# A change to a kernel

A Trainium2 kernel in raw Bass. Each change is traced through the code before it is run; then its result is given, and at the end why.

## The inputs

From the reference program:

~~~python
kernel_name = 'mk_gps_d1_gnn_r8_19b7ab'
~~~

The reference program's inputs, by name, type and shape:

~~~text
x: float32 [2500, 256]
src: int32 [42500]
dst: int32 [42500]
edge_attr_18: float32 [42500, 18]
edge_attr_256: float32 [42500, 256]
edge_attr_54: float32 [42500, 54]
L0_gnn_w_f1a: float32 [54, 64]
L0_gnn_w_f1b: float32 [64, 256]
L0_gnn_w_f2a: float32 [18, 64]
L0_gnn_w_f2b: float32 [64, 256]
L0_gnn_c1_wl: float32 [256, 256]
L0_gnn_c1_bl: float32 [256]
L0_gnn_c1_wr: float32 [256, 256]
L0_gnn_c2_wl: float32 [256, 256]
L0_gnn_c2_bl: float32 [256]
L0_gnn_c2_wr: float32 [256, 256]
L0_gnn_lin1_w: float32 [256, 256]
L0_gnn_lin1_b: float32 [256]
L0_gnn_lin2_w: float32 [256, 256]
L0_gnn_lin2_b: float32 [256]
L0_gnn_cat_w: float32 [512, 256]
L0_gnn_cat_b: float32 [256]
L0_gnn_gn_w: float32 [256]
L0_gnn_gn_b: float32 [256]
L0_gnn_gn_ms: float32 [256]
L0_mix_wq: float32 [256, 256]
L0_mix_bq: float32 [256]
L0_mix_wk: float32 [256, 256]
L0_mix_bk: float32 [256]
L0_mix_wv: float32 [256, 256]
L0_mix_bv: float32 [256]
L0_mix_wo: float32 [256, 256]
L0_mix_bo: float32 [256]
L0_ffn_W_gat: float32 [256, 16]
L0_ffn_att_src: float32 [4, 4]
L0_ffn_att_dst: float32 [4, 4]
L0_ffn_b_gat: float32 [16]
L0_ffn_ln_gamma: float32 [16]
L0_ffn_ln_beta: float32 [16]
L0_ffn_W1: float32 [4, 256, 512]
L0_ffn_b1: float32 [4, 512]
L0_ffn_W2: float32 [4, 512, 256]
L0_ffn_b2: float32 [4, 256]
L0_ffn_edge_index: int32 [2, 131072]
~~~

## The kernel

This version passes the check below. Parts that the changes do not touch are left out, as marked.

~~~python
from contextlib import ExitStack
import numpy as np
import concourse.bass as bass
from concourse import mybir
ALU = mybir.AluOpType
ACT = mybir.ActivationFunctionType
F32 = mybir.dt.float32
BF16 = mybir.dt.bfloat16
I32 = mybir.dt.int32
F22 = mybir.dt.float32r
AX = mybir.AxisListType.X
RMAX = bass.bass_isa.ReduceOp.max
P = 128
N = 2500
C = 256
NB = 125
T = N // NB
NW = 500
NC = N // NW
# ... lines 20 to 25 left out
NWIN = NCH
# ... lines 27 to 31 left out
MIXER = 8 * NC
E2 = 131072
EC = E2 // P
HEADS, NEXP = 4, 4
HE = HEADS * NEXP
# ... lines 37 to 50 stand in the diff
HID = 512
HM = HID // P
HALF = NW // 2
MAGIC = 12582912.0
EPS = 1e-5
class Steps:
    def __init__(self, eng, sem):
        self.eng, self.sem, self.base, self.k = eng, sem, 0, 0
    def did(self, ins):
        ins.then_inc(self.sem, 1)
        self.k += 1
    def settle(self):
        self.eng.wait_ge(self.sem, self.base + self.k)
    def then(self, ins):
        self.did(ins)
        self.settle()
    def restart(self, base):
        self.base, self.k = base, 0
def build(nc, x, src, dst, ea54, ea256, edges, wf1aT, wf1b, wlrT, lin, catw, vecs,
          wkv, bkv, wq, wo, wgat, atts, attd, bgat, lng, lnb,
          w1, b1, w2, b2, out):
    with ExitStack() as ctx:
        def sb(name, shape, dt=F32):
            return ctx.enter_context(nc.sbuf_tensor(name, shape, dt))
        def sem(name):
            return ctx.enter_context(nc.semaphore(name))
        psum = ctx.enter_context(nc.psum_tensor("psum", [P, 8, 512], F32))
        bank = [psum[:, i, :] for i in range(8)]
# ... lines 79 to 84 stand in the diff
        xT = sb("xT", [P, 2, N])
        ident = sb("ident", [P, P])
        iota = sb("iota", [P, DW])
        hmask = sb("hmask", [P, P])
        both = sb("both_windows", [P, WIN])
# ... lines 90 to 101 left out
        b1c = sb("b1c", [P, NEXP * HM])
        fbias = sb("fbias", [P, 4])
        key_total = sb("key_total", [P, 2])
        srt = sb("srt", [P, 8])
        small = sb("small", [P, 2 * NWIN])
        ared = sb("ared", [P, 2 * NWIN])
        cellf = sb("cellf", [P, 8])
        celli = sb("celli", [P, 8], I32)
# ... lines 110 to 113 left out
        second_feature = sb("second_feature", [P, NW])
        digit_pairs = sb("digit_pairs", [P, RB, 2], BF16)
        cnt_upper = sb("cnt_upper", [P, CCOLS], BF16)
        cnt_lower = sb("cnt_lower", [P, CCOLS], BF16)
        srci = sb("srci", [P, IDX, CT], I32)
# ... lines 119 to 124 stand in the diff
        feat = [fraw[:, FT * P * i:FT * P * i + FT * P].rearrange("p (t e) -> p t e", t=FT) for i in range(2)]
        parts = sb("parts", [P, 2 * CH], F22)
        wf = sb("filter_weights", [P, C])
        TU = 2 * DH * TS + DW
        values = [parts[:, TU * i:TU * i + 2 * DH * TS].rearrange("p (k d v) -> p k d v", k=2, d=DH) for i in range(2)]
        digit = [parts[:, TU * i + 2 * DH * TS:TU * i + TU] for i in range(2)]
# ... lines 131 to 172 left out
        Y = cut(low, 0, T, NEXP, C)
# ... lines 174 to 198 left out
        tab = cut(high, o, T, 24); o += T * 24
        td = cut(high, o, T, TD); o += T * TD
# ... lines 201 to 212 left out
        own_exp = cut(high, o, T, HEADS); o += T * HEADS
        last_exp = cut(high, o, T, HEADS); o += T * HEADS
        last = cut(high, o, 24); o += 24
# ... lines 216 to 218 left out
        logit_ends = cut(high, o, 16); o += 16
        logit_ends_all = cut(high, o, 16); o += 16
# ... lines 221 to 260 left out
        waits_passed = sem("waits_passed")
# ... lines 262 to 292 left out
        reduced_over_partitions = sem("reduced_over_partitions")
# ... lines 294 to 321 left out
        sum_rows_ready = sem("sum_rows_ready")
        expert_weights_loaded = [sem(f"expert_weights_loaded{i}") for i in range(2)]
        gat_vectors_loaded = sem("gat_vectors_loaded")
        gat_weights_ready = sem("gat_weights_ready")
# ... lines 326 to 331 stand in the diff
        slow_vector_steps = sem("slow_vector_steps")
        slow_sources_ready = sem("slow_sources_ready")
        slow_sources_gathered = sem("slow_sources_gathered")
        slow_maxima_by_partition = sem("slow_maxima_by_partition")
# ... lines 336 to 338 left out
        last_source_loaded = sem("last_source_loaded")
# ... lines 340 to 349 left out
        hidden_ready = sem("hidden_ready")
        expert_multiplied = sem("expert_multiplied")
# ... lines 352 to 359 left out
        last_arguments = sem("last_arguments")
        last_functions = sem("last_functions")
# ... lines 362 to 368 left out
        def over(v, *shape):
            return v.unsqueeze(len(shape) - 1).broadcast_to(shape)
        @block.sync
        def _(sp):
# ... lines 373 to 396 left out
            npass = sp.value_load(celli[0:1, 0:1], min_val=1, max_val=N // WIN + 1)
            with sp.Fori(0, npass) as p:
                with sp.Fori(0, NCH // IDX) as i:
                    for j in range(IDX):
# ... lines 401 to 403 left out
                        ft = ea54[bass.ds(c, 1)].rearrange("o f t p -> (o f) t p")
# ... lines 405 to 410 left out
                        sp.dma_start(srci[:, a, :], src[bass.ds(c + AHEAD, 1)].rearrange("o p t -> (o p) t")
                                     ).then_inc(indices_loaded[a], 16)
                        sp.dma_start(gate[j % DEPTH], ea256[bass.ds(c, 1)].rearrange("o p (t c) -> (o p) t c", t=CT)
                                     ).then_inc(gate_loaded[j % DEPTH], 16)
            sp.wait_ge(messages_summed, npass * (2 * NCH) + 2 * DEPTH)
            sp.dma_start(esrc, edges[0].rearrange("(p c) -> p c", p=P)).then_inc(second_edges_loaded, 16)
            sp.dma_start(edst, edges[1].rearrange("(p c) -> p c", p=P)).then_inc(second_edges_loaded, 16)
            for e in range(2):
                if e == 1:
# ... lines 420 to 425 stand in the diff
            sp.dma_start(attb[:, HE:2 * HE], attd.partition_broadcast(P)).then_inc(gat_vectors_loaded, 16)
            for i, v in enumerate((bgat, lng, lnb)):
                sp.dma_start(bgb[:, HE * i:HE * i + HE], v.partition_broadcast(P)).then_inc(gat_vectors_loaded, 16)
            sp.dma_start(b2b, b2.rearrange("e c -> (e c)").partition_broadcast(P)).then_inc(gat_vectors_loaded, 16)
            sp.wait_ge(tables_ready, 1)
            for b in ROWS:
                sp.dma_start(source_rows_d.rearrange("(t p) c -> p t c", p=NB)[b], tab[b, :, 0:TS]).then_inc(tables_stored, 16)
            sp.wait_ge(span_compared, 1)
            wide = sp.value_load(celli[0:1, 3:4], min_val=0, max_val=1)
            with sp.If(wide):
# ... lines 436 to 438 left out
                sp.dma_start(segment_maxima_d.rearrange("n h -> (n h)").unsqueeze(0), max_reduced[0:1, :]).then_inc(slow_maxima_stored, 16)
                sp.wait_ge(slow_maxima_stored, 16)
                sp.dma_start(segment_max[0:NB], segment_maxima_d.rearrange("(t p) h -> p t h", p=NB)).then_inc(slow_maxima_loaded, 16)
            sp.wait_ge(tables_ready, 2)
            for b in ROWS:
                sp.dma_start(dest_rows_d.rearrange("(t p) c -> p t c", p=NB)[b], td[b]).then_inc(tables_stored, 16)
            sp.wait_ge(tables_stored, 64)
            sp.dma_start(last[:, 0:TS], source_rows_d[N - 1, :].partition_broadcast(P)).then_inc(last_source_loaded, 16)
            for e in range(2, NEXP):
                sp.wait_ge(expert_multiplied, 2 + 2 * NC * (e - 1))
# ... lines 449 to 453 left out
            sp.dma_start(node_counts[0:NB], counts_d.rearrange("a b -> (a b)").rearrange("(t p) -> p t", p=NB),
                         allow_slow_non_contiguous=True).then_inc(counts_loaded, 16)
# ... lines 456 to 461 left out
        def _(pool):
# ... lines 463 to 471 left out
            pool.partition_all_reduce(ared[:, :], small[:, :], P, RMAX).then_inc(reduced_over_partitions, 1)
            pool.wait_ge(rows_stored, 32 * NC)
            pool.wait_ge(window_bases_ready, 1)
            npass = pool.value_load(celli[0:1, 0:1], min_val=1, max_val=N // WIN + 1)
            with pool.Fori(0, npass) as p:
                with pool.Fori(0, NCH // IDX) as i:
                    for j in range(IDX):
                        pool.wait_ge(indices_loaded[j], (p * (NCH // IDX) + i) * 16 + 16)
                        for h, tiles in enumerate((range(0, 4), range(4, CT))):
                            pool.wait_ge(messages_summed, p * (2 * NCH) + i * (2 * IDX) + (2 * j + h + 1))
                            pool.sem_inc(waits_passed, 1)
                            for t in tiles:
                                pool.indirect_dma_start(
                                    gath[j % DEPTH][:, t, :], None, xn_rows_d,
                                    bass.IndirectOffsetOnAxis(ap=srci[:, j, t:t + 1], axis=0)
                                ).then_inc(sources_gathered[j % DEPTH][h], 16)
# ... lines 488 to 494 stand in the diff
                pool.wait_ge(tables_stored, 32)
                with pool.Fori(0, EC) as c:
                    pool.wait_ge(slow_sources_ready, c + 1)
                    pool.sem_inc(waits_passed, 1)
                    pool.indirect_dma_start(srow, None, source_rows_d,
                                            bass.IndirectOffsetOnAxis(ap=sidx, axis=0)).then_inc(slow_sources_gathered, 16)
# ... lines 501 to 506 stand in the diff
                pool.sem_inc(waits_passed, 1)
                for t in range(G):
                    pool.indirect_dma_start(sources[b][:, t, :], None, source_rows_d,
                                            bass.IndirectOffsetOnAxis(ap=index[b][:, 0, t:t + 1], axis=0)).then_inc(round_gathered[b], 16)
                    pool.indirect_dma_start(dests[b][:, t, :], None, dest_rows_d,
                                            bass.IndirectOffsetOnAxis(ap=index[b][:, 1, t:t + 1], axis=0)).then_inc(round_gathered[b], 16)
            for r in range(ROUNDS):
                gathers(r, r % 2)
            with pool.Fori(0, rem) as r:
                gathers(r + ROUNDS, ROUNDS % 2)
            with pool.Fori(0, NC) as n:
                for h in range(2):
                    pool.wait_ge(last_expert_taken, n * 2 + (h + 1))
                    v = Y[0:NB, bass.ds(n * BW + 2 * h, 2), NEXP - 1, :]
                    pool.tensor_tensor(v, v, b2b[0:NB, C * (NEXP - 1):].unsqueeze(1).broadcast_to((NB, 2, C)),
                                       ALU.add).then_inc(last_expert_biased, 1)
        @block.tensor
        def _(pe):
# ... lines 525 to 661 left out
            with pe.Fori(0, NC) as n:
# ... lines 663 to 668 left out
                pe.sem_inc(waits_passed, 1)
# ... lines 670 to 711 left out
            pe.matmul(bank[6][0:DH * TS, 0:DW], zeros[:, 0:DH * TS], zeros, start=True, stop=True,
# ... lines 713 to 715 left out
            def tile_sums(r, i):
                pe.wait_ge(outer_ready, r * G + (i + 1))
                for k in range(2):
                    ins = pe.matmul(bank[6][0:DH * TS, 0:DW], values[i % 2][:, k].rearrange("p d v -> p (d v)"),
                                    digit[i % 2], start=False, stop=True, skip_group_check=True)
                ins.then_inc(outer_summed, 1)
            def quarter(r, k):
                pe.wait_ge(counts_ready, r * 4 + (k + 1))
                for t in range(QT):
                    ins = pe.matmul(bank[7][0:RB, 0:RB], upper_hot[k % 2][:, t // 2, :, t % 2],
                                    lower_hot[k % 2][:, t // 2, :, t % 2],
                                    start=False, stop=True, skip_group_check=True)
                ins.then_inc(counts_summed, 1)
                tile_sums(r, 2 * k)
                tile_sums(r, 2 * k + 1)
            def hidden(e, n, r, h):
                for mm in range(HM):
                    pe.wait_ge(hidden_ready, r * 8 + (h * 4 + mm + 1))
                    for k in range(2):
                        ins = pe.matmul(bank[mm][:, 0:HALF],
                                        W1s[e % 2][:, k, P * mm:P * mm + P],
                                        xT[:, k, bass.ds(n * NW + h * HALF, HALF)],
                                        start=(k == 0), stop=(k == 1))
                    ins.then_inc(hidden_multiplied, 1)
            def results(e, r, h):
                pe.wait_ge(hidden_ready, r * 8 + (h * 4 + 8))
                for b in range(2):
                    for k in range(HM):
                        ins = pe.matmul(bank[4 + h][0:NB, C * b:C * b + C], hid[h][:, k, NB * b:NB * b + NB],
                                        W2s[e % 2][:, k, :], start=(k == 0), stop=(k == HM - 1))
                ins.then_inc(expert_multiplied, 1)
            def step(e, n, with_round=True):
                r = n + e * NC
# ... lines 749 to 773 stand in the diff
                    tile_sums(i + ROUNDS, t)
            pe.wait_ge(value_sums_copied, 1)
            for b in range(BW):
                ins = pe.transpose(bank[7][0:NB, DH * TS * b:DH * TS * b + DH * TS],
                                   vsum[0:DH * TS, NB * b:NB * b + NB], ident[0:DH * TS, 0:DH * TS])
# ... lines 779 to 788 stand in the diff
            act.sem_inc(filters_multiplied, 4)
            act.sem_inc(messages_summed, 2 * DEPTH)
            act.sem_inc(window_copied, 2)
            act.sem_inc(window_added, 2)
            act.sem_inc(window_transposed, 2)
            act.sem_inc(outer_summed, 2)
            act.sem_inc(counts_summed, 2)
            act.sem_inc(expert_taken, 2)
            act.sem_inc(expert_multiplied, 2)
            act.sem_inc(hidden_ready, 4)
            act.sem_inc(dense_biased, 4)
            act.sem_inc(cat_taken, 2)
            act.sem_inc(cat_multiplied, 2)
            act.sem_inc(windows_moved, 1)
            act.sem_inc(attention_normalised, 2)
            act.sem_inc(mix_taken, 2)
            act.sem_inc(normaliser_taken, 2)
# ... lines 806 to 822 left out
            for t in range(T):
                act.wait_ge(kv_taken, t + 1)
                act.activation(kexp[0:NB, t % KV, :], kraw[0:NB, t % KV, :], ACT.Exp)
# ... lines 826 to 835 left out
            def mixer(p, i):
# ... lines 837 to 841 left out
                if k < 2:
                    act.activation(q_feature[k], bank[7][:, 0:NW], ACT.Exp, bias=col(CBQ, k))
# ... lines 844 to 852 left out
            npass = act.value_load(celli[0:1, 0:1], min_val=1, max_val=N // WIN + 1)
            def select(p, c, j):
                q = p * NCH + c
                act.wait_ge(messages_summed, q * 2 + 4)
                for t in range(CT):
                    ins = act.activation(sel[j][:, t, :], iota[:, 0:WIN], ACT.Abs,
                                         bias=nrel[:, bass.ds(c, 1), t:t + 1].rearrange("p o t -> p (o t)"))
# ... lines 860 to 870 left out
            with act.Fori(0, npass) as p:
# ... lines 872 to 887 left out
            with act.Fori(0, NC) as n:
# ... lines 889 to 893 left out
                for mm in range(2):
                    act.wait_ge(cat_multiplied, n * 2 + (mm + 3))
                    act.activation(HT[:, mm, bass.ds(n * NW, NW)], bank[4 + mm][:, 0:NW], ACT.Identity,
# ... lines 897 to 911 left out
            def exponents(r):
                act.wait_ge(logits_ready, r + 1)
                act.activation(weighted[:, :, HE:TS], edge_logit, ACT.Exp).then_inc(exponents_ready, 1)
            def gelus(e, r, h):
                act.wait_ge(expert_multiplied, r * 2 + (h + 1))
                for mm in range(HM):
# ... lines 918 to 943 stand in the diff
                    exponents(r + ROUNDS)
            act.wait_ge(outer_summed, rem * G + (G * ROUNDS + 2))
            act.copy(vsum[0:DH * TS, :], bank[6][0:DH * TS, 0:DW]).then_inc(value_sums_copied, 1)
            last_gelus(1)
            act.wait_ge(last_arguments, 2)
            act.activation(sd[0:NB, :], scores[0:NB, :, 0], ACT.Sqrt, bias=epsc[0:NB, :]).then_inc(last_functions, 1)
            last_results(1)
            last_gelus(2)
            act.wait_ge(last_arguments, 3)
            act.activation(gates[0:NB], gates[0:NB], ACT.Exp).then_inc(last_functions, 1)
# ... lines 954 to 958 left out
        def _(dve):
            st = Steps(dve, vector_steps)
            TT, TS1, STT = dve.tensor_tensor, dve.tensor_scalar, dve.scalar_tensor_tensor
# ... lines 962 to 966 left out
            st.settle()
# ... lines 968 to 971 left out
            def measure_windows():
                dve.wait_ge(destinations_loaded, 16)
                st.then(dve.tensor_copy(nrel[:, :, :], nrel[:, :, :].bitcast(I32)))
                st.did(dve.tensor_reduce(small[:, 0:NWIN], nrel_w, AX, ALU.min))
                dve.tensor_reduce(small[:, NWIN:2 * NWIN], nrel_w, AX, ALU.max)
                st.settle()
                dve.tensor_scalar(small[:, 0:NWIN], small[:, 0:NWIN], -1.0, None, ALU.mult).then_inc(windows_measured, 1)
            def measure(rows, g):
                for t in range(BW * g, BW * g + BW):
                    st.did(dve.bn_stats(stats[0:NB, t, :], rows[0:NB, t, :]))
                st.settle()
# ... lines 983 to 985 left out
            def normalise(rows, out_rows, k, g):
# ... lines 987 to 989 left out
                for t in range(BW * g, BW * g + BW):
                    TS1(out_rows[0:NB, t, :], rows[0:NB, t, :], mv[0:NB, t, 0:1], rs[0:NB, t:t + 1],
                        ALU.subtract, ALU.mult).then_inc(rows_normalised, 1)
# ... lines 993 to 998 left out
            def place_windows():
                dve.wait_ge(reduced_over_partitions, 1)
                st.did(TT(nrel_w, nrel_w, over(ared[:, 0:NWIN], P, NWIN, CT), ALU.add))
                st.then(TT(small[:, 0:NWIN], ared[:, NWIN:2 * NWIN], ared[:, 0:NWIN], ALU.add))
                st.then(dve.tensor_reduce(cellf[:, 0:1], small[:, 0:NWIN], AX, ALU.max))
                st.then(dve.tensor_copy(celli[:, 0:1], cellf[:, 0:1]))
                st.then(TS1(celli[:, 1:2], celli[:, 0:1], WIN.bit_length() - 1, None, ALU.arith_shift_right))
                st.did(TS1(celli[:, 0:1], celli[:, 1:2], 1.0, None, ALU.add))
                st.did(TS1(nrel[:, :, :], nrel[:, :, :], -1.0, None, ALU.mult))
                st.did(TS1(basef[:, :], ared[0:1, 0:NWIN], -1.0, None, ALU.mult))
                st.settle()
                dve.tensor_copy(basei[:, :], basef[:, :]).then_inc(window_bases_ready, 1)
            dve.wait_ge(weights_loaded[0], 16 * 2)
            def key_map(t):
                dve.wait_ge(k_exponent, t + 1)
                STT(kexp[0:NB, t % KV, :], kexp[0:NB, t % KV, :], 1.0, kraw[0:NB, t % KV, :],
# ... lines 1015 to 1054 left out
            def mixer(p, i):
                n, k = divmod(i, 8)
                m = p * NC + n
                if k < 2:
                    dve.wait_ge(q_exponent, m * 2 + (k + 1))
                    STT(q_feature[k], q_feature[k], 1.0, bank[7][:, 0:NW], ALU.min, ALU.add).then_inc(q_feature_ready, 1)
# ... lines 1061 to 1100 left out
            def add_window(p, c, w):
# ... lines 1102 to 1104 left out
                dve.sem_inc(waits_passed, 1)
                at = dve.value_load(basei[0:1, bass.ds(c, 1)], min_val=0, max_val=N)
                TT(hT[:, :, bass.ds(at, WIN)], hT[:, :, bass.ds(at, WIN)],
                   bank[6][:, 0:4 * WIN].rearrange("p (f w) -> p f w", f=4), ALU.add).then_inc(window_added, 1)
            U3 = NCH // DEPTH
            with dve.Fori(0, npass) as p:
# ... lines 1111 to 1117 left out
                st.did(TS1(nrel[:, :, :], nrel[:, :, :], float(WIN), None, ALU.add))
                st.then(TS1(basef[:, :], basef[:, :], float(WIN), float(N), ALU.add, ALU.min))
                st.settle()
# ... lines 1121 to 1123 left out
            def sort_step(st, s):
                st.did(dve.max(srt[:, :], ekey))
                st.settle()
                dve.sem_inc(waits_passed, 1)
                st.did(dve.match_replace(ekey, srt[:, :], ekey, 0.0))
                st.then(dve.tensor_copy(kbuf[:, bass.ds(s * 8, 8)], srt[:, :]))
                dve.sem_inc(waits_passed, 1)
            def leaky(n):
                for u in range(4):
                    dve.wait_ge(dense_biased, n * 4 + (u + 5))
                    STT(L[:, u, :], L[:, u, :], 0.1, L[:, u, :], ALU.mult, ALU.max).then_inc(dense_leaky, 1)
            def measure_features(n):
                dve.wait_ge(cat_taken, n * 2 + 4)
                for mm in range(2):
                    st.did(dve.bn_stats(gstat[:, mm, bass.ds(n, 1), :].rearrange("p o s -> p (o s)"),
                                        HT[:, mm, bass.ds(n * NW, NW)]))
# ... lines 1140 to 1143 left out
            st.then(TS1(emask, edst, float(N), None, ALU.is_lt))
            A, B = cnt_a[:, 0:EC], cnt_b[:, 0:EC]
            st.then(STT(A, esrc, float(N - 1), emask, ALU.is_ge, ALU.mult))
            st.did(TT(emask, emask, A, ALU.subtract))
            st.then(STT(ekey, edst, 4096.0, esrc, ALU.mult, ALU.add))
            st.did(STT(ekey, ekey, 1.0, emask, ALU.add, ALU.mult))
            dve.tensor_reduce(small[:, 0:1], emask, AX, ALU.add).then_inc(windows_measured, 1)
            st.then(STT(B, edst, 1.0, A, ALU.add, ALU.mult))
            dve.sem_inc(windows_measured, 1)
            st.then(TS1(cnt_a, cnt_b, -0.5, 1.0 / RB, ALU.add, ALU.mult))
            st.then(TS1(cnt_a, cnt_a, -0.5, MAGIC, ALU.add, ALU.add))
            st.then(TS1(cnt_a, cnt_a, -MAGIC, None, ALU.add))
            st.then(STT(cnt_b, cnt_a, -float(RB), cnt_b, ALU.mult, ALU.add))
            st.did(dve.tensor_copy(cnt_upper[:, :], cnt_a))
            st.then(TS1(cnt_lower[:, :], cnt_b, -1.0, None, ALU.add))
# ... lines 1159 to 1168 stand in the diff
            done = 0
            for n in range(1, NC):
                leaky(n)
# ... lines 1172 to 1177 stand in the diff
            st.restart(v0)
            st.settle()
            sort_steps, st = st, Steps(dve, vector_steps_second_half)
            dve.sem_inc(waits_passed, 1)
            for mm in range(2):
                st.did(dve.bn_aggr(gmv[:, mm, :], gstat[:, mm, :, :]))
            st.settle()
            st.then(STT(cols[:, 2 * CMU:2 * CMU + 2], gmv[:, :, 0], -1.0, cols[:, 2 * CGM:2 * CGM + 2],
# ... lines 1186 to 1200 left out
            def fold_logits():
                dve.wait_ge(gat_vectors_loaded, 16 * 7)
                for i in range(2):
                    for k in range(2):
                        st.did(TT(weighted.rearrange("p a b -> p (a b)")[:, (2 * i + k) * HE:(2 * i + k + 1) * HE], wg[:, k, 0:HE],
                                  attb[:, HE * i:HE * i + HE], ALU.mult))
                st.settle()
                for i in range(2):
                    for k in range(2):
                        ins = dve.tensor_reduce(wg[:, k, HE + 4 * i:HE + 4 * i + 4],
                                                weighted.rearrange("p a b -> p (a b)")[:, (2 * i + k) * HE:(2 * i + k + 1) * HE]
                                                .rearrange("p (h e) -> p h e", h=HEADS), AX, ALU.add)
# ... lines 1213 to 1226 left out
            with dve.Fori(0, srem) as s:
                sort_steps.restart(s * 3 + v0)
                sort_step(sort_steps, s + SORTED)
            sort_steps.restart(srem * 3 + v0)
            sort_steps.settle()
            dve.sem_inc(waits_passed, 1)
            dve.memset(zeros, 0.0).then_inc(sums_cleared, 1)
            dve.wait_ge(tables_multiplied, 1)
# ... lines 1235 to 1240 stand in the diff
            st.did(dve.tensor_copy(td[0:NB, :, 0:4], tab[0:NB, :, TS:24]))
# ... lines 1242 to 1249 stand in the diff
            dve.sem_inc(waits_passed, 1)
            wide = dve.value_load(celli[0:1, 3:4], min_val=0, max_val=1)
            with dve.If(wide):
                slow_steps = Steps(dve, slow_vector_steps)
                slow_steps.did(dve.memset(max_table_flat, 0.0))
                slow_steps.did(dve.tensor_scalar(niota[:, 0:P], iota[:, 0:P], 0.0, None, ALU.add))
                slow_steps.settle()
                for b in range(1, -(-N // P)):
                    w = min(P, N - P * b)
                    slow_steps.did(TS1(niota[:, P * b:P * b + w], iota[:, 0:w], float(P * b), None, ALU.add))
                dve.wait_ge(slow_edges_loaded, 32)
                slow_steps.settle()
                with dve.Fori(0, EC) as c:
                    slow_steps.restart(c * (4 + 2 * HEADS) + (1 + -(-N // P)))
                    slow_steps.settle()
                    slow_steps.did(dve.tensor_copy(sdf, sdst[:, bass.ds(c, 1)]))
                    slow_steps.then(dve.tensor_copy(srel[:, 0:1], ssrc[:, bass.ds(c, 1)]))
                    slow_steps.then(TS1(srel[:, 0:1], srel[:, 0:1], float(N - 1), None, ALU.min))
                    dve.tensor_copy(sidx, srel[:, 0:1]).then_inc(slow_sources_ready, 1)
                    dve.wait_ge(slow_sources_gathered, c * 16 + 16)
                    slow_steps.then(TT(srel, srow[:, HE:TS], logit_ends_all[:, 4:8], ALU.add))
                    for h in range(HEADS):
                        slow_steps.then(TS1(max_candidate, niota, sdf, srel[:, h:h + 1], ALU.is_equal, ALU.mult))
                        slow_steps.then(TT(max_table[:, :, h], max_table[:, :, h], max_candidate, ALU.max))
                dve.sem_inc(slow_maxima_by_partition, 1)
                dve.wait_ge(slow_maxima_loaded, 16)
                slow_steps.restart(EC * (4 + 2 * HEADS) + (1 + -(-N // P)))
                slow_steps.then(TT(segment_max[0:NB], segment_max[0:NB], logit_ends_all[0:NB, 4:8].unsqueeze(1).broadcast_to((NB, T, 4)), ALU.subtract))
                slow_steps.then(TT(segment_max[0:NB], segment_max[0:NB], tab[0:NB, :, HE:TS], ALU.max))
# ... lines 1279 to 1284 stand in the diff
                st.then(TS1(key_int, kbuf[:, bass.ds(r * G, G)], -1.0, None, ALU.add))
                st.did(TS1(index_b[:, 0], key_int, 4095, None, ALU.bitwise_and))
                st.then(TS1(dest_int, key_int, 12, None, ALU.arith_shift_right))
                st.did(TS1(index_b[:, 0], index_b[:, 0], float(N - 1), None, ALU.min))
                st.did(TS1(digits_b[:, 0], dest_int, 0.5, 1.0 / DW, ALU.add, ALU.mult))
                st.then(TS1(index_b[:, 1], dest_int, 0.0, None, ALU.max))
                st.then(TS1(digits_b[:, 0], digits_b[:, 0], -0.5, MAGIC, ALU.add, ALU.add))
                st.then(TS1(digits_b[:, 0], digits_b[:, 0], -MAGIC, None, ALU.add))
                STT(digits_b[:, 1], digits_b[:, 0], -float(DW), dest_int, ALU.mult, ALU.add).then_inc(round_indices_ready, 1)
            def logits(r, b, use):
                dve.wait_ge(round_gathered[b], use * (32 * G))
                st.then(TT(edge_logit, sources[b][:, :, HE:TS], dests[b][:, :, 0:4], ALU.add))
                st.then(STT(edge_logit, edge_logit, 0.2, edge_logit, ALU.mult, ALU.max))
                TT(edge_logit, edge_logit, dests[b][:, :, 4:8], ALU.subtract).then_inc(logits_ready, 1)
            def weigh(r, b, following, first=False):
                dve.wait_ge(round_indices_ready, r + 1)
                if not first:
                    dve.wait_ge(outer_ready, r * G)
                st.did(TT(upper_digit_hot, over(digits[b][:, 0], P, G, DH), iota[:, 0:DH].unsqueeze(1).broadcast_to((P, G, DH)), ALU.is_equal))
                st.did(dve.tensor_copy(lower_digit, digits[b][:, 1]))
                dve.wait_ge(exponents_ready, r + 1)
                st.then(TT(weighted[:, :, 0:HE].rearrange("p t (h e) -> p t h e", h=HEADS),
                           sources[b][:, :, 0:HE].rearrange("p t (h e) -> p t h e", h=HEADS),
                           over(weighted[:, :, HE:TS], P, G, HEADS, NEXP), ALU.mult))
# ... lines 1309 to 1311 left out
                st.then(TT(weighted_parts[:, :, 1, :].bitcast(F22), weighted, weighted_parts[:, :, 0, :], ALU.subtract))
            def tile(r, i):
                dve.wait_ge(outer_summed, r * G + (i + 1))
                TS1(digit[i % 2], iota[:, :], lower_digit[:, i:i + 1], None, ALU.is_equal)
                TT(values[i % 2], upper_digit_hot[:, i:i + 1, :].unsqueeze(3).broadcast_to((P, 2, DH, TS)),
                   weighted_parts[:, i, :, :].unsqueeze(2).broadcast_to((P, 2, DH, TS)), ALU.mult).then_inc(outer_ready, 1)
            def quarter(r, k):
                dve.wait_ge(counts_summed, r * 4 + (k + 1))
                for buf, of in ((upper_hot[k % 2], cnt_upper), (lower_hot[k % 2], cnt_lower)):
                    pairs = of[:, bass.ds(r * (4 * QT) + k * QT, QT)].rearrange("p (q s) -> p q s", s=2)
                    ins = TT(buf, pairs.unsqueeze(2).broadcast_to((P, QT // 2, RB, 2)),
                             digit_pairs[:, :, :].unsqueeze(1).broadcast_to((P, QT // 2, RB, 2)), ALU.is_equal)
                ins.then_inc(counts_ready, 1)
                tile(r, 2 * k)
# ... lines 1326 to 1339 stand in the diff
                for h in range(2):
                    dve.wait_ge(expert_multiplied, r * 2 + (h + 3))
# ... lines 1342 to 1347 stand in the diff
                for k in range(4):
                    quarter(r, k)
# ... lines 1350 to 1357 stand in the diff
                tile(ROUNDS, t)
            v0 = st.k
            with dve.If(rem - 1):
                with dve.Fori(1, rem) as r:
                    st.restart(r * per_round + (v0 - per_round))
                    logits(r + ROUNDS, ROUNDS % 2, r + (ROUNDS // 2 + 1))
                    weigh(r + ROUNDS, ROUNDS % 2, r + (ROUNDS + 1))
                    assert st.k == per_round
                    for t in range(G):
                        tile(r + ROUNDS, t)
            st.restart(rem * per_round + (v0 - per_round))
            dve.wait_ge(last_functions, 2)
            dve.wait_ge(counts_loaded, 16)
            st.did(TT(last_exp[R], last_exp[R], over(node_counts[R], NB, T, 4), ALU.mult))
            h4 = lambda v: v.rearrange("p t (h e) -> p t h e", h=HEADS)
            st.then(TT(h4(f1[R]), h4(tab[R, :, 0:HE]), over(own_exp[R], NB, T, HEADS, NEXP), ALU.mult))
            st.did(TT(own_exp[R], own_exp[R], last_exp[R], ALU.add))
            st.then(TT(h4(f2[R]), last[R, 0:HE].unsqueeze(1).broadcast_to((NB, T, HE)).rearrange("p t (h e) -> p t h e", h=HEADS),
                       over(last_exp[R], NB, T, HEADS, NEXP), ALU.mult))
            dve.wait_ge(value_sums_transposed, 1)
            st.then(dve.tensor_copy(agg[R].rearrange("p (d b) v -> p d b v", d=DH),
                                    bank[7][R, 0:T * TS].rearrange("p (b d v) -> p d b v", b=BW, d=DH)))
            st.did(TT(agg[R, :, 0:HE], agg[R, :, 0:HE], f1[R], ALU.add))
            st.then(TT(agg[R, :, HE:TS], agg[R, :, HE:TS], own_exp[R], ALU.add))
            st.did(TT(agg[R, :, 0:HE], agg[R, :, 0:HE], f2[R], ALU.add))
            st.then(TS1(own_exp[R], agg[R, :, HE:TS], 1e-16, None, ALU.add))
            st.then(dve.reciprocal(own_exp[R], own_exp[R]))
            st.then(TT(h4(f1[R]), h4(agg[R, :, 0:HE]), over(own_exp[R], NB, T, HEADS, NEXP), ALU.mult))
            def by_value(i):
                return bgb[R, HE * i:HE * i + HE].unsqueeze(1).broadcast_to((NB, T, HE))
            st.then(TT(f1[R], f1[R], by_value(0), ALU.add))
            st.then(dve.tensor_reduce(t1[R], f1[R], AX, ALU.add))
            st.then(TS1(t1[R], t1[R], -1.0 / HE, None, ALU.mult))
            st.then(TT(f1[R], f1[R], over(t1[R], NB, T, HE), ALU.add))
            st.then(TT(f2[R], f1[R], f1[R], ALU.mult))
            st.then(dve.tensor_reduce(t2[R], f2[R], AX, ALU.add))
            TS1(scores[R, :, 0], t2[R], 1.0 / HE, None, ALU.mult).then_inc(last_arguments, 1)
            dve.wait_ge(last_functions, 3)
            st.then(dve.reciprocal(t1[R], sd[R, :]))
            st.then(TT(f1[R], f1[R], over(t1[R], NB, T, HE), ALU.mult))
            st.then(TT(f1[R], f1[R], by_value(1), ALU.mult))
            st.then(TT(f1[R], f1[R], by_value(2), ALU.add))
            st.then(dve.tensor_reduce(scores[R], f1[R].rearrange("p t (h e) -> p t e h", h=HEADS), AX, ALU.add))
            st.did(TS1(scores[R], scores[R], 1.0 / HEADS, None, ALU.mult))
            st.then(dve.memset(rank[R], 0.0))
            for i in range(4):
                for j in range(i + 1, 4):
                    st.then(TT(t2[R], scores[R, :, i], scores[R, :, j], ALU.is_ge))
                    st.did(TT(rank[R, :, j], rank[R, :, j], t2[R], ALU.add))
                    st.did(TT(rank[R, :, i], rank[R, :, i], t2[R], ALU.subtract))
                    st.settle()
            for i in range(4):
                st.did(TS1(rank[R, :, i], rank[R, :, i], float(3 - i), None, ALU.add))
            st.then(dve.tensor_reduce(t1[R], scores[R], AX, ALU.max))
            TT(gates[R], scores[R], over(t1[R], NB, T, 4), ALU.subtract).then_inc(last_arguments, 1)
            dve.wait_ge(last_functions, 4)
            st.then(STT(gates[R], rank[R], 1.5, gates[R], ALU.is_lt, ALU.mult))
            st.then(dve.tensor_reduce(t1[R], gates[R], AX, ALU.add))
            st.then(dve.reciprocal(t1[R], t1[R]))
            st.then(TT(gates[R], gates[R], over(t1[R], NB, T, 4), ALU.mult))
            for g in range(NC):
                for e in range(NEXP):
                    if e == NEXP - 1:
                        dve.wait_ge(last_expert_biased, 2 * g + 2)
                    for b in range(BW):
                        t = g * BW + b
                        ins = STT(x_rows[R, t, :], Y[R, t, e, :], gates[R, t, e:e + 1], x_rows[R, t, :], ALU.mult, ALU.add)
                        if e == NEXP - 1 and b == BW - 1:
# ... lines 1426 to 1428 left out
                    if e < NEXP - 1:
                        st.settle()
# ... lines 1431 to 1469 left out
~~~

## The check

Each version is built for the chip and then run in the instruction-level simulator with its race detector on. The run must end, and the outputs must be finite and agree with the reference within bounds. A version can fail by a data race, a semaphore race, a deadlock, NaN or inf, wrong values, a read of memory that it has not written, or a refusal by the build. The simulator fills memory that was never written with NaN and refuses most reads of bytes that still belong to an earlier tile.

## Change 1, to the kernel above

~~~diff
--- before.py
+++ after.py
@@ -37,14 +37,17 @@
 TS = HE + HEADS
 TD = 2 * HEADS
 G = 8
-ROUNDS = NC * (NEXP - 1)
+ROUNDS = 12
+LEAD = 3
+STEPS = NC * (NEXP - 1)
 DW = 500
 DH = N // DW
-QT = 18
+QT = 22
 SAFE = 16.0
-SORTS = 4
-SORTED = SORTS * (NC - 1)
-SORT_BLOCKS = (0, 5, 5, 6, 0)
+SORT_BLOCKS = (0, 5, 5, 5, 0)
+SORTED = sum(SORT_BLOCKS)
+EVEN = 72
+TAIL = 8 * SORTED - EVEN
 KCAP = EC + 4 * G
 RB = 50
 CCOLS = 4 * QT * ROUNDS
@@ -79,6 +82,7 @@
         xn_rows_d = nc.dram_tensor("xn_rows", [N, C], F32).ap()
         source_rows_d = nc.dram_tensor("source_rows", [N, TS], F32).ap()
         dest_rows_d = nc.dram_tensor("dest_rows", [N, TD], F32).ap()
+        tails_d = nc.dram_tensor("tails", [2 * P, TAIL], F32).ap()
         counts_d = nc.dram_tensor("counts", [RB, RB], F32).ap()
         segment_maxima_d = nc.dram_tensor("segment_maxima", [N, HEADS], F32).ap()
         x_rows = sb("x_rows", [P, T, C])
@@ -119,6 +123,8 @@
         shared = sb("shared", [P, KCAP + 2 * CCOLS])
         kbuf = shared[:, 0:KCAP]
         cnt_a = shared[:, KCAP:KCAP + CCOLS]
+        tail = cnt_a[:, 0:TAIL]
+        tail_live = cnt_a[:, TAIL:2 * TAIL]
         cnt_b = shared[:, KCAP + CCOLS:KCAP + 2 * CCOLS]
         wsum = [shared[:, 4 * P * i:4 * P * i + 4 * P] for i in range(2)]
         fraw = shared[:, 8 * P:8 * P + 2 * FT * P]
@@ -326,6 +332,10 @@
         tables_multiplied = sem("tables_multiplied")
         logits_reduced = sem("logits_reduced")
         tables_ready = sem("tables_ready")
+        tails_sorted = sem("tails_sorted")
+        tails_stored = sem("tails_stored")
+        tails_loaded = sem("tails_loaded")
+        rounds_counted = sem("rounds_counted")
         tables_stored = sem("tables_stored")
         span_compared = sem("span_compared")
         slow_edges_loaded = sem("slow_edges_loaded")
@@ -420,6 +430,12 @@
                     sp.wait_ge(windows_measured, 3)
                 sp.dma_start(W1s[e], w1[e].rearrange("(k p) n -> p k n", p=P)).then_inc(expert_weights_loaded[e], 16)
                 sp.dma_start(W2s[e], w2[e].rearrange("(k p) n -> p k n", p=P)).then_inc(expert_weights_loaded[e], 16)
+            sp.wait_ge(tails_sorted, 1)
+            for i in range(2):
+                sp.dma_start(tails_d[P * i:P * i + P, :], kbuf[:, EVEN:EVEN + TAIL]).then_inc(tails_stored, 16)
+            sp.wait_ge(tails_stored, 32)
+            skewed = bass.AP(tails_d.tensor, 0, [[TAIL, P], [2 * TAIL + 1, TAIL]])
+            sp.dma_start(tail, skewed, allow_slow_non_contiguous=True).then_inc(tails_loaded, 16)
             sp.wait_ge(sum_by_feature_ready, NC)
             sp.dma_start(wg[:, :, 0:HE], wgat.rearrange("(k p) n -> p k n", p=P)).then_inc(gat_vectors_loaded, 16)
             sp.dma_start(attb[:, 0:HE], atts.partition_broadcast(P)).then_inc(gat_vectors_loaded, 16)
@@ -488,7 +504,7 @@
             pool.wait_ge(windows_measured, 2)
             pool.partition_all_reduce(ared[:, 0:1], small[:, 0:1], P, RMAX).then_inc(reduced_over_partitions, 1)
             pool.wait_ge(logits_reduced, 1)
-            pool.partition_all_reduce(logit_ends_all[:, 0:8], logit_ends[:, 0:8], P, RMAX).then_inc(reduced_over_partitions, 1)
+            pool.partition_all_reduce(logit_ends_all[:, 0:9], logit_ends[:, 0:9], P, RMAX).then_inc(reduced_over_partitions, 1)
             pool.wait_ge(span_compared, 1)
             wide = pool.value_load(celli[0:1, 3:4], min_val=0, max_val=1)
             with pool.If(wide):
@@ -501,6 +517,7 @@
                 pool.wait_ge(slow_maxima_by_partition, 1)
                 pool.partition_all_reduce(max_reduced, max_table_flat, P, RMAX).then_inc(slow_maxima_reduced, 1)
             pool.wait_ge(tables_stored, 64)
+            pool.wait_ge(rounds_counted, 1)
             rem = pool.value_load(celli[0:1, 2:3], min_val=1, max_val=(EC - G * ROUNDS) // G + 1)
             def gathers(r, b):
                 pool.wait_ge(round_indices_ready, r + 1)
@@ -749,25 +766,26 @@
                 for h in range(2):
                     hidden(e, n, r, h)
                 if with_round:
-                    quarter(r - 1, 0)
+                    quarter(r - LEAD, 0)
                 for h in range(2):
                     pe.wait_ge(expert_taken, r * 2 + (h + 1))
                     results(e, r, h)
                     if with_round and h == 0:
-                        quarter(r - 1, 1)
-                        quarter(r - 1, 2)
+                        quarter(r - LEAD, 1)
+                        quarter(r - LEAD, 2)
                 if with_round:
-                    quarter(r - 1, 3)
+                    quarter(r - LEAD, 3)
             for e in range(NEXP - 1):
                 pe.wait_ge(expert_weights_loaded[e % 2], 32 * (e // 2 + 1))
                 if e == 0:
-                    step(0, 0, False)
-                with pe.Fori(0 if e else 1, NC) as n:
+                    with pe.Fori(0, LEAD) as n:
+                        step(0, n, False)
+                with pe.Fori(0 if e else LEAD, NC) as n:
                     step(e, n)
             e = NEXP - 1
             pe.wait_ge(expert_weights_loaded[e % 2], 32 * (e // 2 + 1))
-            step(e, 0)
-            pe.wait_ge(tables_ready, 2)
+            step(e, 0, False)
+            pe.wait_ge(rounds_counted, 1)
             rem = pe.value_load(celli[0:1, 2:3], min_val=1, max_val=(EC - G * ROUNDS) // G + 1)
             with pe.Fori(0, rem) as i:
                 for t in range(G):
@@ -779,10 +797,10 @@
             ins.then_inc(value_sums_transposed, 1)
             with pe.Fori(1, NC) as n:
                 for h in range(2):
-                    hidden(e, n, n + ROUNDS, h)
+                    hidden(e, n, n + STEPS, h)
                 for h in range(2):
                     pe.wait_ge(last_expert_taken, n * 2 + (h - 1))
-                    results(e, n + ROUNDS, h)
+                    results(e, n + STEPS, h)
         @block.scalar
         def _(act):
             act.sem_inc(messages_ready, 2)
@@ -918,26 +936,26 @@
                     act.wait_ge(hidden_multiplied, r * 8 + (h * 4 + mm + 1))
                     act.activation(hid[h][:, mm, :], bank[mm][:, 0:HALF],
                                    ACT.Gelu, bias=b1c[:, e * HM + mm:e * HM + mm + 1]).then_inc(hidden_ready, 1)
-            act.wait_ge(last_arguments, 1)
-            act.activation(own_exp[0:NB], own_exp[0:NB], ACT.Exp).then_inc(last_functions, 1)
-            act.activation(last_exp[0:NB], last_exp[0:NB], ACT.Exp).then_inc(last_functions, 1)
-            for e in range(NEXP - 1):
-                with act.Fori(0, NC) as n:
-                    for h in range(2):
-                        gelus(e, n + e * NC, h)
-                    exponents(n + e * NC)
+            for s in range(STEPS):
+                for h in range(2):
+                    gelus(s // NC, s, h)
+                if s == LEAD - 1:
+                    act.wait_ge(last_arguments, 1)
+                    act.activation(own_exp[0:NB], own_exp[0:NB], ACT.Exp).then_inc(last_functions, 1)
+                    act.activation(last_exp[0:NB], last_exp[0:NB], ACT.Exp).then_inc(last_functions, 1)
+                if s >= LEAD - 1:
+                    exponents(s - LEAD + 1)
             def last_gelus(n):
                 for h in range(2):
-                    gelus(NEXP - 1, ROUNDS + n, h)
+                    gelus(NEXP - 1, STEPS + n, h)
             def last_results(n):
                 for h in range(2):
-                    act.wait_ge(expert_multiplied, 2 * (ROUNDS + n) + h + 3)
+                    act.wait_ge(expert_multiplied, 2 * (STEPS + n) + h + 3)
                     act.copy(Y[0:NB, n * BW + 2 * h:n * BW + 2 * h + 2, NEXP - 1, :],
                              bank[4 + h][0:NB, :].rearrange("p (b c) -> p b c", b=2)).then_inc(last_expert_taken, 1)
             last_gelus(0)
             last_results(0)
-            exponents(ROUNDS)
-            act.wait_ge(tables_ready, 2)
+            act.wait_ge(rounds_counted, 1)
             rem = act.value_load(celli[0:1, 2:3], min_val=1, max_val=(EC - G * ROUNDS) // G + 1)
             with act.If(rem - 1):
                 with act.Fori(1, rem) as r:
@@ -1159,10 +1177,14 @@
             dve.wait_ge(reduced_over_partitions, 2)
             S0 = 8 * SORTED
             st.did(TS1(cellf[:, 1:2], ared[:, 0:1], 1.0 / 8, -(S0 - 7.5) / 8 - 0.5, ALU.mult, ALU.add))
-            st.then(TS1(cellf[:, 2:3], ared[:, 0:1], 1.0 / G, -(G * ROUNDS - G + 0.5) / G - 0.5, ALU.mult, ALU.add))
-            st.then(TS1(cellf[:, 1:3], cellf[:, 1:3], MAGIC, None, ALU.add))
-            st.then(TS1(cellf[:, 1:3], cellf[:, 1:3], -MAGIC, 1.0, ALU.add, ALU.max))
-            st.then(dve.tensor_copy(celli[:, 1:3], cellf[:, 1:3]))
+            st.settle()
+            st.then(TS1(cellf[:, 1:2], cellf[:, 1:2], MAGIC, None, ALU.add))
+            st.then(TS1(cellf[:, 2:3], cellf[:, 1:2], -MAGIC, None, ALU.add))
+            st.did(TS1(cellf[:, 1:2], cellf[:, 2:3], 1.0, None, ALU.max))
+            st.did(TS1(cellf[:, 4:5], cellf[:, 2:3], 0.5, None, ALU.is_gt))
+            st.then(TS1(cellf[:, 2:3], cellf[:, 2:3], float((S0 - G * ROUNDS) // G), None, ALU.add))
+            st.did(TT(cellf[:, 4:5], cellf[:, 4:5], cellf[:, 2:3], ALU.mult))
+            st.then(dve.tensor_copy(celli[:, 1:2], cellf[:, 1:2]))
             dve.sem_inc(waits_passed, 1)
             srem = dve.value_load(celli[0:1, 1:2], min_val=1, max_val=EC // 8 - SORTED)
             measure_features(0)
@@ -1172,6 +1194,19 @@
                 for s in range(done, done + SORT_BLOCKS[n]):
                     sort_step(st, s)
                 done += SORT_BLOCKS[n]
+                if n == NC - 2:
+                    dve.sem_inc(tails_sorted, 1)
+                if n == NC - 1:
+                    dve.wait_ge(tails_loaded, 16)
+                    st.then(TS1(tail_live, tail, 0.5, None, ALU.is_gt))
+                    st.did(dve.tensor_reduce(small[:, 1:2], tail_live, AX, ALU.add))
+                    st.settle()
+                    for s in range(TAIL // 8):
+                        dve.sem_inc(waits_passed, 1)
+                        st.then(dve.max(srt[:, :], tail))
+                        dve.sem_inc(waits_passed, 1)
+                        st.did(dve.match_replace(tail, srt[:, :], tail, 0.0))
+                        st.then(dve.tensor_copy(kbuf[:, EVEN + 8 * s:EVEN + 8 * s + 8], srt[:, :]))
                 measure_features(n)
             assert done == SORTED
             v0 = v0 + st.k
@@ -1235,6 +1270,7 @@
             dve.tensor_copy(tab[0:NB], bank[4][0:NB, 0:24 * T].rearrange("p (t c) -> p t c", t=T)).then_inc(tables_ready, 1)
             dve.wait_ge(tables_ready, 1)
             st.then(dve.memset(logit_ends, -3e38))
+            st.did(dve.tensor_copy(logit_ends[:, 8:9], small[:, 1:2]))
             st.did(dve.tensor_reduce(logit_ends[0:NB, 0:4], tab[0:NB, :, HE:TS].rearrange("p t h -> p h t"), AX, ALU.max))
             st.then(dve.tensor_reduce(logit_ends[0:NB, 4:8], tab[0:NB, :, HE:TS].rearrange("p t h -> p h t"), AX, ALU.min))
             TS1(logit_ends[0:NB, 4:8], logit_ends[0:NB, 4:8], -1.0, None, ALU.mult).then_inc(logits_reduced, 1)
@@ -1242,8 +1278,8 @@
             dve.wait_ge(reduced_over_partitions, 3)
             st.then(TT(td[0:NB, :, 4:8], tab[0:NB, :, TS:24],
                        logit_ends_all[0:NB, 0:4].unsqueeze(1).broadcast_to((NB, T, 4)), ALU.add))
-            st.then(TT(logit_ends[:, 8:12], logit_ends_all[:, 0:4], logit_ends_all[:, 4:8], ALU.add))
-            st.then(dve.tensor_reduce(cellf[:, 3:4], logit_ends[:, 8:12], AX, ALU.max))
+            st.then(TT(logit_ends[:, 12:16], logit_ends_all[:, 0:4], logit_ends_all[:, 4:8], ALU.add))
+            st.then(dve.tensor_reduce(cellf[:, 3:4], logit_ends[:, 12:16], AX, ALU.max))
             st.then(TS1(cellf[:, 3:4], cellf[:, 3:4], SAFE, None, ALU.is_gt))
             dve.tensor_copy(celli[:, 3:4], cellf[:, 3:4]).then_inc(span_compared, 1)
             dve.wait_ge(span_compared, 1)
@@ -1279,6 +1315,13 @@
                 slow_steps.then(TT(td[0:NB, :, 4:8], tab[0:NB, :, TS:24], segment_max[0:NB], ALU.add))
             STT(td[0:NB, :, 4:8], td[0:NB, :, 4:8], 0.2, td[0:NB, :, 4:8], ALU.mult, ALU.max).then_inc(tables_ready, 1)
             dve.wait_ge(tables_ready, 2)
+            st.then(TS1(cellf[:, 5:6], logit_ends_all[:, 8:9], 1.0 / G, (EVEN - G * ROUNDS + 3.5) / G, ALU.mult, ALU.add))
+            st.then(TS1(cellf[:, 5:6], cellf[:, 5:6], MAGIC, None, ALU.add))
+            st.then(TS1(cellf[:, 5:6], cellf[:, 5:6], -MAGIC, 1.0, ALU.add, ALU.max))
+            st.then(TT(cellf[:, 5:6], cellf[:, 5:6], cellf[:, 4:5], ALU.max))
+            dve.tensor_copy(celli[:, 2:3], cellf[:, 5:6]).then_inc(rounds_counted, 1)
+            dve.wait_ge(rounds_counted, 1)
+            dve.sem_inc(waits_passed, 1)
             rem = dve.value_load(celli[0:1, 2:3], min_val=1, max_val=(EC - G * ROUNDS) // G + 1)
             def prepare(r, b):
                 index_b, digits_b = index[b], digits[b]
@@ -1326,14 +1369,7 @@
                 tile(r, 2 * k + 1)
             prepare(0, 0)
             prepare(1, 1)
-            dve.wait_ge(last_source_loaded, 16)
             R = slice(0, NB)
-            st.did(TT(own_exp[R], tab[R, :, HE:TS], tab[R, :, TS:24], ALU.add))
-            st.then(TT(last_exp[R], tab[R, :, TS:24], last[R, HE:TS].unsqueeze(1).broadcast_to((NB, T, 4)), ALU.add))
-            st.did(STT(own_exp[R], own_exp[R], 0.2, own_exp[R], ALU.mult, ALU.max))
-            st.then(STT(last_exp[R], last_exp[R], 0.2, last_exp[R], ALU.mult, ALU.max))
-            st.did(TT(own_exp[R], own_exp[R], td[R, :, 4:8], ALU.subtract))
-            TT(last_exp[R], last_exp[R], td[R, :, 4:8], ALU.subtract).then_inc(last_arguments, 1)
             per_round = 15
             def take(e, n):
                 r = n + e * NC
@@ -1342,6 +1378,16 @@
                     TT(Y[0:NB, bass.ds(n * BW + 2 * h, 2), e, :], bank[4 + h][0:NB, :].rearrange("p (b c) -> p b c", b=2),
                        b2b[0:NB, C * e:C * e + C].unsqueeze(1).broadcast_to((NB, 2, C)), ALU.add).then_inc(expert_taken, 1)
             take(0, 0)
+            take(0, 1)
+            dve.wait_ge(last_source_loaded, 16)
+            st.did(TT(own_exp[R], tab[R, :, HE:TS], tab[R, :, TS:24], ALU.add))
+            st.then(TT(last_exp[R], tab[R, :, TS:24], last[R, HE:TS].unsqueeze(1).broadcast_to((NB, T, 4)), ALU.add))
+            st.did(STT(own_exp[R], own_exp[R], 0.2, own_exp[R], ALU.mult, ALU.max))
+            st.then(STT(last_exp[R], last_exp[R], 0.2, last_exp[R], ALU.mult, ALU.max))
+            st.did(TT(own_exp[R], own_exp[R], td[R, :, 4:8], ALU.subtract))
+            TT(last_exp[R], last_exp[R], td[R, :, 4:8], ALU.subtract).then_inc(last_arguments, 1)
+            for s in range(2, LEAD):
+                take(0, s)
             logits(0, 0, 1)
             weigh(0, 0, 2, first=True)
             for r in range(ROUNDS):
@@ -1350,8 +1396,7 @@
                     if k == 1:
                         logits(r + 1, (r + 1) % 2, (r + 1) // 2 + 1)
                 weigh(r + 1, (r + 1) % 2, r + 3 if r + 3 <= ROUNDS else ROUNDS + 1 if r + 1 == ROUNDS else None)
-                if r + 1 < ROUNDS:
-                    take((r + 1) // NC, (r + 1) % NC)
+                take((r + LEAD) // NC, (r + LEAD) % NC)
             dve.wait_ge(counts_summed, 4 * ROUNDS + 2)
             dve.tensor_copy(pair_counts[0:RB, 0:RB], bank[7][0:RB, 0:RB]).then_inc(counts_copied, 1)
             for t in range(G):
~~~

### Trace

**Step 1. The hunks in order.**
- Constants: ROUNDS 15 to 12, LEAD=3, STEPS=15, QT 18 to 22, SORT_BLOCKS sums to 15, so SORTED=15, EVEN=72, TAIL=48. CCOLS=4·22·12=1056 (was 1080).
- `tails_d`, DRAM [256,48].
- `tail`, `tail_live`: cnt_a columns 0:48 and 48:96.
- Four semaphores.
- SP: stores kbuf[:,72:120] twice, loads it skewed into `tail`.
- Pool: all-reduce of 9 columns; wait on `rounds_counted`.
- PE: rounds lag steps by LEAD; the fourth expert's first step has no round; STEPS replaces ROUNDS in indices.
- ACT: a Python loop of 15 steps, `exponents(s - LEAD + 1)`.
- DVE: srem arithmetic on cellf 1, 2, 4; the tail sort; logit_ends column 8; span columns moved to 12:16; round count into celli 2; own_exp/last_exp block moved; takes shifted.

**Step 2. Sizes.** KCAP=1056, shared=1056+2112=3168 columns (was 3216). `fraw` ends at 1024+256·FT; it fitted in 3216, so FT is at most 8 and the end at most 3072: it fits. cnt_a[:,0:EC] needs 1024 of 1056. Counts cover 12·88=1056 columns. QT=22 is even, so QT//2=11. The hot buffers' declarations are left out; growth is small (4 buffers, 400 bytes each if [QT/2,RB,2] bf16) and the total cannot be formed. Columns 1024:1056 of cnt_b are filled, if anywhere, in left-out lines; that range only shrank.

**Step 3. The skewed read.** Element (p,j) is at 48p+97j, that is row p+2j, column j. The last is 6096+4559=10655, below 12288. Rows p+2j reach 221, and rows 128 on are the second copy, so column j is a rotation of source partitions by 2j: each key lands exactly once. The DRAM side has 4-byte runs; 6144 in all over 16 engines is 384 each, far under the 65,535 limit in the Trainium skill's DMA page. `sp.wait_ge(tails_stored, 32)` takes the full sum of both stores, so the load is ordered.

**Step 4. Does the store see complete kbuf?** `dve.sem_inc(tails_sorted, 1)` is a sequencer instruction, which the Trainium skill's PSUM page warns does not signal completion. At n=3 the last `sort_step` ends in `st.then(dve.tensor_copy(kbuf...` , whose settle precedes the increment. The earlier copies out of cnt_a and cnt_b are settled too by `st.then(TS1(cnt_lower...`. So writing `tail` over cnt_a is safe.

**Step 5. Tail sort.** DVE at n=4 sorts no blocks, waits `tails_loaded` 16, then six trips: max waits, match_replace and copy are both settled before the next max. Columns 72..119 are rewritten after both stores were waited for by SP. The later `sort_step(sort_steps, s + SORTED)` starts at 120: no overlap. The added steps enter st.k before `v0 = v0 + st.k`, so later bases follow. Could SP block DVE? Behind its edge loads and before this wait SP needs only `windows_measured` 3, incremented before the loop. The gat loads come after, and are first awaited in `fold_logits`, later. No cycle.

**Step 6. Round count.** For a tail maximum L, the formula rounds (L−20.5)/8: L=24 gives 0, 25 gives 1, 48 gives 3, which is ceil((L−24)/8), then max 1. For a partition with M>120, cellf 2 rounds (M−116.5)/8 = ceil((M−120)/8), plus (120−96)/8=3; the is_gt mask gates it. The largest is 113+3=116, bound 117. In `TT(cellf[:, 4:5]...` the added value of cellf 2 is settled by `st.then`. Is the write of cellf 2 unsafe behind the un-waited reads of it? DVE is strict FIFO on the skill's pages, and the measured stale case is read after write; whether that covers this write is left open. Passing code overwrites `dest_int` in the next prepare too, but there behind the settled `key_int` step, which is issued after the last STT reader.

With rem=3 the last prepare is round 15, columns 120:128, which the srem trip (at least one) writes. For M over 120 the prepare one round further reads columns past the sorted part; no gather or weigh consumes it, and those bytes' history lies partly in left-out lines.

**Step 7. Column 8.** The memset is settled, `small[:, 1:2]` is copied on all 128 partitions and settled by the following `st.then` before `logits_reduced`. Pool reads 0:9; DVE reads logit_ends_all[:,8:9] after `reduced_over_partitions` 3. The span uses 12:16 of 16. Whether an unseen line rewrites small[:,1:2] between cannot be read. celli 2 is written once, and Pool, PE, ACT and DVE each wait `rounds_counted` 1 before loading it.

**Step 8. First trips of the pipeline.** DVE: prepare 0 and 1, take 0, take 1, own/last arguments, take 2, logits 0, weigh 0. ACT: gelus 0, 1, 2, then `last_arguments` 1, then exponents 0. Take 2 needs results(2), which need gelus 2, issued before the wait: no cycle. PE step 3: hidden(3), `quarter(0,0)` waits counts_ready 1 from DVE after weigh 0. Results(3,0) wait expert_taken 7; 2 preset plus 6 taken is 8. Then quarters 1 and 2, results(3,1) at 8, quarter 3. DVE weigh(1) waits exponents_ready 2, from ACT after gelus(3), which needs only hidden(3) and results(2). Take(3) follows.

**Step 9. Middle and last trips.** r=5: quarters of round 5 go with PE step 8, then take 8; exponents(6) follow gelus 8. r=11: PE step 14, logits(12,0,7): buffer 0 holds rounds 0,2,…,12, the seventh use. weigh(12) awaits exponents_ready 13, from s=14. take(14) gives 30 takes plus 2; PE's step(3,0) needs 31 and 32. counts_summed 50 is 48+2. The remainder uses buffer 12%2=0 and use r+7: r=1 is the eighth. Following values: r=9 gives 12, r=10 None, r=11 gives 13 in buffer 0, which the remainder uses. `last_results(0)` waits 33 and 34, results of step 15, with 2 preset.

**Step 10. Moved block.** own_exp and last_exp read tab, td and last, none of which a printed line writes between old and new place; DVE still waits `last_source_loaded` and later `last_functions` 2. Bank 7 is copied to pair_counts before the tiles that the transposes depend on.

**Step 11. Weighing.** No fault was found in the printed lines. The riskiest new access is the DMA from kbuf and the rewrite of kbuf[:,72:120]; `dve.wait_ge(tails_loaded, 16)` closes it. Remaining doubt lies in unseen declarations. The forecast is that it passes.

Verdict before the run: it passes the check (chance of passing: 80 in 100).

### Result

The version failed with a data race.

~~~text
PsumBankConflict: PSUM bank conflict (core 0): PE WRITE(psum) and the earlier DVE READ(psum) both use PSUM bank 4, partitions 0-31, and nothing orders them: the earlier instruction is DVE instruction #771 and engine PE is only synchronized with DVE instructions through #770.
Prior Instruction I-10680 : DVE TensorCopy wait:S[tables_multiplied]>=1 out=[dt.float32@high_set+9216:[[13440, 125], [1, 480]]] in=[dt.float32@psum_set+2048:[[4096, 125], [1, 480]]]  update:S[tables_ready]++1
Current Instruction I-4118 :  PE Matmult wait:S[hidden_ready]>=R[PE_tmp_4107] out=[dt.float32@psum_set+2048:[[4096, 125], [1, 256]]] in=[dt.float32@high_set+1024:[[13440, 128], [1, 256]], dt.float32@high_set+4096:[[13440, 128], [1, 125]]] start_tensor_calc=True stop_tensor_calc=False tile_size=(128, 128) tile_position=(0, 0) 
~~~

## Trying a fix

PE's matmul writes bank 4, partitions 0-124, waiting on `hidden_ready`: it is `results(0, 0, 0)`. DVE instruction #771 is the copy of `tab` out of bank 4; PE is ordered only behind DVE's #770. The wait `expert_taken` 1 passes on ACT's preset of 2. `hidden_ready` 8 is the preset 4 plus four gelus. Formerly ACT awaited `last_arguments` 1 before any gelu, and DVE raised it after `tables_ready` 2, so the matmul came behind the copy. The change moved that wait behind `gelus` of step 2. ACT must again follow DVE's table work before its first gelu. A wait for `tables_ready` 1 on PE would order bank 4 only; `tables_ready` 2 on ACT also keeps the first writes of `hid` behind the slow branch, whose buffers likely share memory.

~~~diff
--- before.py
+++ after.py
@@ -937,4 +937,5 @@
                     act.activation(hid[h][:, mm, :], bank[mm][:, 0:HALF],
                                    ACT.Gelu, bias=b1c[:, e * HM + mm:e * HM + mm + 1]).then_inc(hidden_ready, 1)
+            act.wait_ge(tables_ready, 2)
             for s in range(STEPS):
                 for h in range(2):
~~~

The gelus now follow `tables_ready` 2, and `results(0, 0, 0)` needs four of them, so bank 4 is written after DVE's copy. No cycle appears: DVE formerly passed `tables_ready` 2 with ACT stopped at the same place for a later DVE increment, and takes 0 and 1 come after it. The lead of three steps and the late `last_arguments` wait stay. The remaining risk is a second fault in later rounds or left-out declarations that this early stop hid. Chance of passing: 85 in 100.

The patched version passed the check.

The pass confirms that gelus behind `tables_ready` 2 leave the bank conflict ordered; the patched version was not run on a chip. The patch cures the fault, with more order than the reported fault needs: `tables_ready` 1 marks the `tab` copy. Waiting for 2 gives up an overlap of step 0's gelus with DVE's `td` work. Its reason, buffers shared with `hid`, guesses at left-out lines.

## Why change 1 failed

The rule, from the message and the Trainium skill's PSUM page, is that two engines on one bank and quadrant must be ordered. Before the change the chain copy → `last_arguments` → gelu → `hidden_ready` → matmul gave that order.

A chip is exposed too: that page says overlap raises PSUM_COLLISION and corrupts data, and a late copy would read expert results. Whether the timings meet there was not run.

The trace in hindsight. Steps 8 and 10 went wrong. Step 8 listed "gelus 0, 1, 2, then `last_arguments` 1" and tested that order only for a cycle. Step 10 checked the moved block's operands `tab`, `td` and `last`, but not what the moved wait had been ordering. Both assumed that a wait protects only the data named beside it.

Step 1 listed neither the moved `last_arguments` wait on ACT nor any PSUM bank, and no step followed bank 4. Step 11 was wrong as well: it called the kbuf DMA the riskiest access and left the remaining doubt to unseen declarations. The printed code sufficed: the `tab` copy reads `bank[4]`, `results` writes `bank[4 + h]`, and the presets already meet the `expert_taken` waits of step 0. That leaves `hidden_ready` to carry the order.

The counts of steps 3, 6 and 9 hold on a recount.

To carry over. When a wait moves later on one engine, list what the instructions formerly behind it release on other engines, and check that each buffer or PSUM bank reused there still has an ordered path from its last access on another engine; a wait already met by a preset increment gives no order behind that access.
